# A change to a kernel

A Trainium2 kernel in raw Bass. Each change is traced through the code before it is run; then its result is given, and at the end why.

## The inputs

From the reference program:

~~~python
kernel_name = 'mk_flamingo_gated_d4_seqx_r8_4cd68b'
~~~

The reference program's inputs, by name, type and shape:

~~~text
x: float32 [16, 128, 128]
ctx_1024: float32 [16, 128, 128]
mask_1x1xSxS2_ik0: int32 [1, 1, 128, 128]
g_xattn: float32 [4]
g_ffn: float32 [4]
L0_ffn_Wr: float32 [128, 8]
L0_ffn_Wg: float32 [8, 128, 256]
L0_ffn_Wu: float32 [8, 128, 256]
L0_ffn_Wd: float32 [8, 256, 128]
L1_xattn_hW: float32 [128, 128]
L1_xattn_hb: float32 [128]
L1_xattn_cW: float32 [128, 128]
L1_xattn_cb: float32 [128]
L1_xattn_qW: float32 [128, 128]
L1_xattn_qb: float32 [128]
L1_xattn_kW: float32 [128, 128]
L1_xattn_kb: float32 [128]
L1_xattn_vW: float32 [128, 128]
L1_xattn_vb: float32 [128]
L1_xattn_oW: float32 [128, 128]
L1_xattn_ob: float32 [128]
L1_ffn_router_w: float32 [16, 128]
L1_ffn_bias: float32 [16]
L1_ffn_gate_w: float32 [16, 128, 128]
L1_ffn_up_w: float32 [16, 128, 128]
L1_ffn_down_w: float32 [16, 128, 128]
L1_ffn_sh_gate_w: float32 [128, 256]
L1_ffn_sh_up_w: float32 [128, 256]
L1_ffn_sh_down_w: float32 [256, 128]
L2_xattn_Wq: float32 [128, 128]
L2_xattn_bq: float32 [128]
L2_xattn_Wk: float32 [128, 128]
L2_xattn_bk: float32 [128]
L2_xattn_Wv: float32 [128, 128]
L2_xattn_bv: float32 [128]
L2_xattn_Wo: float32 [128, 128]
L2_xattn_bo: float32 [128]
L2_ffn_slot_init: float32 [64, 128]
L2_ffn_slot_scale: float32 [64, 1]
L2_ffn_w1: float32 [64, 256]
L2_ffn_b1: float32 [64]
L2_ffn_w2: float32 [64, 64]
L2_ffn_b2: float32 [64]
L2_ffn_gru_wih: float32 [384, 128]
L2_ffn_gru_whh: float32 [384, 128]
L2_ffn_gru_bih: float32 [384]
L2_ffn_gru_bhh: float32 [384]
L2_ffn_wv: float32 [128, 128]
L2_ffn_bv: float32 [128]
L2_ffn_wo: float32 [128, 128]
L2_ffn_bo: float32 [128]
L2_ffn_tau: float32 [1]
L3_xattn_w_q: float32 [128, 128]
L3_xattn_b_q: float32 [128]
L3_xattn_w_k: float32 [128, 128]
L3_xattn_b_k: float32 [128]
L3_xattn_w_v: float32 [128, 128]
L3_xattn_b_v: float32 [128]
L3_xattn_w_o: float32 [128, 128]
L3_xattn_b_o: float32 [128]
L3_ffn_gate_w: float32 [32, 128]
L3_ffn_gate_bias: float32 [32]
L3_ffn_w_gate: float32 [32, 64, 128]
L3_ffn_w_up: float32 [32, 64, 128]
L3_ffn_w_down: float32 [32, 128, 64]
L3_ffn_sh_gate: float32 [128, 128]
L3_ffn_sh_up: float32 [128, 128]
L3_ffn_sh_down: float32 [128, 128]
~~~

## The kernel

This version passes the check below. Parts that the changes do not touch are left out, as marked.

~~~python
from contextlib import ExitStack
import numpy as np
import concourse.bass as bass
from concourse import mybir
F32 = mybir.dt.float32
BF16 = mybir.dt.bfloat16
I32 = mybir.dt.int32
F32R = mybir.dt.float32r
ALU = mybir.AluOpType
ACT = mybir.ActivationFunctionType
AX = mybir.AxisListType
P = 128
# ... lines 13 to 29 left out
MOE = {
    1: dict(E=8, F=256, SH=0, K=2, GK=0),
    3: dict(E=16, F=128, SH=256, K=4, GK=2),
    7: dict(E=32, F=64, SH=128, K=8, GK=4),
# ... lines 34 to 39 left out
LAG = 8
GATES, UPS, ACTIVE, HIDDEN, BROADCAST = 2, 3, 3, LAG + 2, 6
MAIN = (1, 3, 4, 6, 7)
STEP = {p: NG * at for at, p in enumerate(MAIN)}
# ... lines 44 to 46 left out
SMALL = dict(
# ... lines 48 to 60 left out
CONST = dict(ident=(P, P), causal=(P, P), up=(P, 2 * P), rowmask=(P, HEAD_TILES))
def columns(table):
    at, n = {}, 0
    for name, (rows, cols) in table.items():
        at[name] = (rows, n, cols)
        n += cols
    return at, n
SMALL_AT, SMALL_N = columns(SMALL)
CONST_AT, CONST_N = columns(CONST)
FIRST_N = PHASES + MOE[1]["E"]
WIDE_AT = SMALL_AT["Wq4"][1]
class Place:
    def __init__(self):
        self.no, self.n0, self.r0, self.d0, self.k0 = {}, {}, {}, {}, {}
        n = r = d = k = 0
        for at, (p, m) in enumerate(MOE.items()):
            self.no[p], self.n0[p], self.r0[p], self.d0[p], self.k0[p] = NG * at, n, r, d, k
# ... lines 78 to 84 left out
PLACE = Place()
class Steps:
    def __init__(self, eng, sem):
        self.eng, self.sem, self.n = eng, sem, 0
    def add(self, instruction):
        instruction.then_inc(self.sem, 1)
        self.n += 1
        return self.n
    def settle(self, n=None):
        self.eng.wait_ge(self.sem, self.n if n is None else n)
# ... lines 95 to 99 left out
def build(nc, small_d, const_d, constb_d, x_d, ctx_d, mask_d, moe_d, out_d, wrow_d):
    with ExitStack() as ctx:
# ... lines 102 to 108 left out
        def sem(name):
            if name not in sems:
                sems[name] = ctx.enter_context(nc.semaphore(name))
            return sems[name]
# ... lines 113 to 124 left out
        def S(name, a=0, b=None):
            rows, at, cols = SMALL_AT[name]
            return small[0:rows, at + a:at + (cols if b is None else b)]
        def K(name):
            rows, at, cols = CONST_AT[name]
            return const[0:rows, at:at + cols]
# ... lines 131 to 166 left out
        def norm_stats(st, g):
            for j in range(GB):
                st.add(nc.vector.bn_stats(out=stats[:, j, :], in_=token_tile(g, j)))
            st.settle()
            for j in range(GB):
                st.add(nc.vector.bn_aggr(out=mv[:, j, :], in_=stats[:, j, :]))
            st.settle()
            nc.vector.tensor_scalar(var[:], mv[:, :, 1], LN_EPS, None, ALU.add).then_inc(sem("var_ready"), 1)
# ... lines 175 to 180 left out
        def finish_dve(dve, g, s):
            dve.wait_ge(sem("yt_ready"), s)
            nc.vector.tensor_tensor(X[:, bass.ds(g * TG, TG)], X[:, bass.ds(g * TG, TG)], T[:],
                                    ALU.add).then_inc(sem("x_updated"), 1)
            dve.wait_ge(sem("x_updated"), s)
        def finish_pe(pe, s):
            pe.wait_ge(sem("xhat_t_ready"), s + 1)
# ... lines 188 to 191 left out
        def norm_pe(pe, s, h):
            pe.wait_ge(sem("xhat_ready"), s + 1)
            if s > 1:
                pe.wait_ge(sem("x_updated"), s - 1)
# ... lines 196 to 198 left out
        def norm_act(act, s, h):
            act.wait_ge(sem("xt_ready"), s + 1)
            nc.scalar.copy(xhat_t[h][:], T[:]).then_inc(sem("xhat_t_ready"), 1)
        def result_act(act, p, s):
# ... lines 203 to 205 left out
            nc.scalar.activation(ysb[:], Y[:], ACT.Identity, bias=ybias[:, p:p + 1],
                                 scale=tgate[:, p:p + 1]).then_inc(sem("ysb_ready"), 1)
# ... lines 208 to 230 left out
        def p0_pe(pe):
# ... lines 232 to 237 left out
            def result(g):
# ... lines 239 to 249 left out
            result(0)
            result(1)
            norm_pe(pe, 0, 0)
            result(2)
            pe.wait_ge(sem("first_loaded"), 16)
            route_pe(pe, 1)
            result(3)
        def p0_dve(dve, st):
# ... lines 258 to 267 left out
            def apply(g):
                dve.wait_ge(sem("p0_rstd"), g + 1)
                for j in range(GB):
                    ins = v.tensor_scalar(xhat0[g][:, j * P:(j + 1) * P], token_tile(g, j),
                                          mv0[:, g, j, 0:1], rstd0[:, g, j:j + 1], ALU.subtract, ALU.mult)
                ins.then_inc(sem("p0_xhat"), 1)
# ... lines 274 to 279 left out
            def update(g):
                dve.wait_ge(sem("p0_out"), g + 1)
                x = X[:, g * TG:(g + 1) * TG]
                v.scalar_tensor_tensor(x, OUT0[g][:], tgate[:, 0:1], x, ALU.mult, ALU.add)\
                    .then_inc(sem("p0_updated"), 1)
                dve.wait_ge(sem("p0_updated"), g + 1)
# ... lines 286 to 288 left out
            apply(0)
            mask(0)
            apply(1)
# ... lines 292 to 294 left out
            update(0)
            norm_stats(st, 0)
            statistics(3)
            norm_apply(dve, 0, 0, 0)
            apply(2)
            mask(2)
            apply(3)
            mask(3)
            x_low_dve(dve, 1)
            update(1)
            update(2)
            for _ in route_dve(dve, st, 1):
                pass
            update(3)
        def p0_act(act):
# ... lines 310 to 316 left out
            scores_act(act, 1)
            for k in range(2):
                weights_hi(act, 1, 3, k)
        def p0_pool(pool, power):
# ... lines 321 to 329 left out
            power(0)
# ... lines 331 to 353 left out
        def setup_pe(pe, step):
            mm = nc.tensor.matmul
            if step == 0:
                pe.wait_ge(sem("weights_loaded"), 16)
                pe.wait_ge(sem("w_row_ready"), 1)
# ... lines 359 to 368 left out
            else:
                pe.wait_ge(sem("setup_read"), 2)
                pe.wait_ge(sem("logits_read"), PLACE.no[1] + 2)
# ... lines 372 to 378 left out
        def setup_dve(dve, st):
# ... lines 380 to 431 left out
            st.add(v.reciprocal(rtau[:], rtau[:]))
# ... lines 433 to 458 left out
        route = {}
        for p, m in MOE.items():
            E, NGR = m["E"], m["E"] // m["EG"]
            t = dict(
                vals=sb(f"vals{p}", [P, GB, E + 8 - m["K"]]), rep=sb(f"rep{p}", [P, GB, 8]),
                work=sb(f"work{p}", [P, GB, E + 8 - m["K"]]), m8=sb(f"m8_{p}", [P, GB, 8]),
                msk=sb(f"msk{p}", [P, GB, E]), sig=sb(f"sig{p}", [P, GB, E]),
                w=sb(f"w{p}", [P, GB, E]), tot=sb(f"tot{p}", [P, GB]), rec=sb(f"rec{p}", [P, GB]),
                comb=sb(f"comb{p}", [P, GB, E]))
            if not m["GK"]:
                t.update(r1=sb(f"r1_{p}", [P, GB, E]))
            if m["GK"]:
                t.update(
# ... lines 472 to 475 left out
            route[p] = t
# ... lines 477 to 492 left out
        def normed(dve, st, t, E, factor, eps):
# ... lines 494 to 498 left out
            st.add(v.reciprocal(t["rec"][:], t["tot"][:]))
# ... lines 500 to 503 left out
        def logits_of(p):
            return T[:, 0:GB * MOE[p]["E"]].rearrange("p (j e) -> p j e", j=GB)
        def route_top2(dve, st, p, g):
            m, t, v = MOE[p], route[p], nc.vector
            E, k = m["E"], PLACE.no[p] + g
            dve.wait_ge(sem("logits"), k + 1)
            v.tensor_copy(t["vals"][:, :, 0:E], logits_of(p)).then_inc(sem("logits_read"), 1)
            dve.wait_ge(sem("logits_read"), k + 1)
            yield
            yield from top_k(st, t["vals"], t["m8"], t["rep"], t["work"], m["K"])
            v.tensor_tensor(t["r1"][:], t["vals"][:, :, 0:E], t["m8"][:, :, 0:1].to_broadcast([P, GB, E]),
                            ALU.subtract).then_inc(sem("shifted"), 1)
            st.add(v.tensor_scalar(t["msk"][:], t["work"][:, :, 0:E], TAKEN, None, ALU.is_equal))
            st.settle()
            yield
            dve.wait_ge(sem("exp_ready"), k + 1)
            st.add(v.tensor_tensor(t["w"][:], t["sig"][:], t["msk"][:], ALU.mult))
            st.settle()
            yield from normed(dve, st, t, E, 1.0, 0.0)
        def route_groups(dve, st, p, g):
# ... lines 524 to 529 stand in the diff
            at = 0
            for d in (1, 2, 3):
                st.add(v.tensor_tensor(t["pair"][:, :, at:at + 4 - d], t["s"][:, :, 0:4 - d],
                                       t["s"][:, :, d:4], ALU.add))
                at += 4 - d
            st.settle()
            st.add(v.tensor_reduce(t["gv"][:, :, 0:NGR], t["pair"][:].rearrange("p (j n) e -> p j n e", j=GB),
                                   AX.X, ALU.max))
            st.settle()
            yield
# ... lines 540 to 560 left out
            st.add(v.tensor_tensor(t["w"][:], t["sig"][:], t["msk"][:], ALU.mult))
# ... lines 562 to 565 left out
        class Stream:
            def __init__(self, phases, ride):
                self.groups = [(p, g) for p in phases for g in range(NG)]
                self.first, self.chunks, self.at, self.ride = [], [], {}, {}
                for G, (p, g) in enumerate(self.groups):
                    self.first.append(len(self.chunks))
                    self.chunks += [(G, i) for i in range(MOE[p]["NC"])]
                self.n0 = PLACE.n0[phases[0]]
                end = len(self.groups) - 1
                for G, (p, g) in enumerate(self.groups):
                    NC = MOE[p]["NC"]
                    to = self.groups[G + 1][0] if G < end else None
                    if G == end:
                        table = dict(xt=1, query=3, key=6, value=9, result=LAG + 3) if ride else dict(result=LAG + 2)
# ... lines 580 to 586 stand in the diff
                        self.at[what, self.first[G] + i] = G
                    if G < end:
                        self.at["stats", self.first[G] + NC - 7] = G
                if ride:
                    for g in range(NG):
                        u = self.first[g + 1] + LAG + 4
                        for engine, table in RIDE.items():
                            for d, steps in table.items():
                                for what in steps:
# ... lines 596 to 602 left out
        RIDE = dict(
            pe={1: ("k",), 2: ("v",), 4: ("xt",), 5: ("q",), 6: ("score",), 10: ("turn",), 11: ("av",), 12: ("out",)},
            act={1: ("k",), 4: ("xt",), 5: ("q",), 7: ("exp",), 10: ("turn",)},
            dve={0: ("stats",), 2: ("v",), 3: ("apply",), 6: ("max",), 8: ("norm",), 11: ("add_q",), 12: ("update",)},
            pool={1: ("power",), 4: ("bias",)},
        )
        STREAMS = (Stream((1, 3), True), Stream((7,), False))
        def ride_pe(pe, g, what):
# ... lines 611 to 621 left out
            elif what == "xt":
# ... lines 623 to 635 left out
            elif what == "turn":
# ... lines 637 to 650 left out
        def ride_act(act, g, what):
# ... lines 652 to 654 left out
            elif what == "xt":
# ... lines 656 to 660 left out
            elif what == "exp":
                act.wait_ge(sem("ride_nb"), g + 1)
                for j in range(GB):
                    ins = nc.scalar.activation(pr2[:, tiles(j)], R[:, tiles(j)], ACT.Exp, bias=nb2[:, j:j + 1],
                                               scale=SCALE2, accum_out=rs2[:, j:j + 1])
# ... lines 666 to 669 left out
        def ride_dve(dve, st, g, what):
# ... lines 671 to 681 left out
            elif what == "apply":
# ... lines 683 to 695 left out
            elif what == "norm":
                dve.wait_ge(sem("ride_exp"), g + 1)
                st.add(v.reciprocal(ri2[:], rs2[:]))
# ... lines 699 to 710 left out
        def ride_pool(pool, g, what):
            gp = nc.gpsimd
            if what == "power":
# ... lines 714 to 724 left out
        def after_down(eng, p, g, i):
            if i == MOE[p]["NC"] - 1:
                eng.wait_ge(sem("y_ready"), STEP[p] + g + 1)
            else:
                eng.wait_ge(sem("down_mm"), PLACE.d0[p] + g * (MOE[p]["NC"] - 1) + i + 1)
        def route_pe(pe, p):
            pe.wait_ge(sem("xhat_t_ready"), STEP[p] + 1)
            for j in range(GB):
                ins = nc.tensor.matmul(logits_of(p)[:, j, :], xhat_t[0][:, j * P:(j + 1) * P], S(f"Wr{p}"),
                                       start=True, stop=True)
            ins.then_inc(sem("logits"), 1)
        def turn_pe(pe, p):
            pe.wait_ge(sem("comb_ready"), PLACE.no[p] + 1)
            for j in range(GB):
                ins = nc.tensor.transpose(T[0:MOE[p]["E"], j * P:(j + 1) * P], route[p]["comb"][:, j, :], ident)
            ins.then_inc(sem("turned"), 1)
        def x_high_act(act, p):
            act.wait_ge(sem("xhat_t_ready"), STEP[p] + 1)
            nc.scalar.copy(x_hi[0], xhat_t[0][:]).then_inc(sem("x_hi_ready"), 1)
        def scores_act(act, p, g=0):
            if MOE[p]["GK"]:
                act.wait_ge(sem("logits"), PLACE.no[p] + g + 1)
                nc.scalar.activation(route[p]["sig"][:], logits_of(p), ACT.Sigmoid)\
                    .then_inc(sem("logits_read"), 1)
            else:
                act.wait_ge(sem("shifted"), PLACE.no[p] + g + 1)
                nc.scalar.activation(route[p]["sig"][:], route[p]["r1"][:], ACT.Exp)\
                    .then_inc(sem("exp_ready"), 1)
        def turned_act(act, p, g=0):
            k = PLACE.no[p] + g
            act.wait_ge(sem("turned"), k + 1)
            if k:
                act.wait_ge(sem("w_stored"), 16 * k)
            nc.scalar.copy(w_row[0:MOE[p]["E"], :], T[0:MOE[p]["E"], :]).then_inc(sem("w_row_ready"), 1)
        def x_low_dve(dve, p):
            dve.wait_ge(sem("x_hi_ready"), PLACE.no[p] + 1)
            nc.vector.tensor_tensor(x_lo[0], xhat_t[0][:], x_hi[0].bitcast(F32), ALU.subtract)\
                .then_inc(sem("x_lo_ready"), 1)
        def route_dve(dve, st, p):
            return routing(dve, st, p, 0)
        def stream_down(pe, run, c):
# ... lines 766 to 777 left out
            else:
                pe.wait_ge(sem("weighted"), PLACE.r0[p] + g * m["NR"] + i - m["SHARED"] + 1)
# ... lines 780 to 783 left out
        def stream_pe(pe, run):
# ... lines 785 to 791 left out
            def logits(p, g):
                pe.wait_ge(sem("xhat_t_ready"), STEP[p] + g + 1)
                for j in range(GB):
                    ins = nc.tensor.matmul(logits_of(p)[:, j, :], xhat_t[g % 2][:, j * P:(j + 1) * P], S(f"Wr{p}"),
                                           start=True, stop=True)
                ins.then_inc(sem("logits"), 1)
            def turn(p, g):
                pe.wait_ge(sem("comb_ready"), PLACE.no[p] + g + 1)
                for j in range(GB):
                    ins = nc.tensor.transpose(T[0:MOE[p]["E"], j * P:(j + 1) * P], route[p]["comb"][:, j, :], ident)
                ins.then_inc(sem("turned"), 1)
# ... lines 803 to 807 left out
            def result(s):
# ... lines 809 to 812 left out
            for n in range(end + LAG - (REST if run is STREAMS[0] else 0)):
                if n < end:
                    G, i = run.chunks[n]
                    p, g = run.groups[G]
                    if i == 0:
                        pe.wait_ge(sem("x_lo_ready"), PLACE.no[p] + g + 1)
# ... lines 819 to 825 left out
                    if n >= UPS:
                        pe.wait_ge(sem("product_ready"), n0 + n - UPS + 1)
                    elif p == 1 and n == 2:
                        pe.wait_ge(sem("p0_updated"), 2)
                    product(B[GATES + n % UPS][:], 1, slice(at, at + P), x_hi[g % 2], x_lo[g % 2])\
                        .then_inc(sem("upper_mm"), 1)
                    if (p, n) == (1, 2):
                        turn(1, 0)
                    if p == 1 and n in SETUP_PE:
# ... lines 835 to 857 stand in the diff
                    compact_pe(pe, 4, 0, "q")
                if run.hook("key", n) is not None:
                    pe.wait_ge(sem("compact_lo_q"), 1)
                    compact_pe(pe, 4, 0, "k")
                if run.hook("value", n) is not None:
                    pe.wait_ge(sem("compact_lo_k"), 1)
                    values_pe(pe, 4, 0)
                G = run.hook("logits", n)
# ... lines 866 to 871 stand in the diff
                    p, g = run.groups[G]
                    if G + 1 == len(run.groups) and run is STREAMS[0]:
                        pe.wait_ge(sem("heads_v_ready"), 1)
                    elif G + 1 == len(run.groups):
                        pe.wait_ge(sem("w_row_ready"), PLACE.no[p] + g + 1)
                    else:
                        pe.wait_ge(sem("logits_read"), PLACE.no[p] + g + 2)
                    result(run.step(G))
                G = run.hook("turn", n)
                if G is not None:
                    p, g = run.groups[G + 1]
                    if run.step(G):
                        pe.wait_ge(sem("x_updated"), run.step(G))
                    else:
                        pe.wait_ge(sem("setup_read"), 3)
                    turn(p, g)
# ... lines 888 to 891 left out
        def stream_act(act, run):
            n0 = run.n0
            for n, (G, i) in enumerate(run.chunks):
                p, g = run.groups[G]
                if i == LAG and G > 0:
                    result_act(act, run.groups[G - 1][0], run.step(G) - 1)
                act.wait_ge(sem("gated_mm"), n0 + n + 1)
                if n >= ACTIVE:
                    act.wait_ge(sem("product_ready"), n0 + n - ACTIVE + 1)
# ... lines 901 to 912 stand in the diff
                    norm_act(act, s, s % 2)
                    if H + 1 < len(run.groups):
                        nc.scalar.copy(x_hi[s % 2], T[:]).then_inc(sem("x_hi_ready"), 1)
                for kq, what in (("q", "query"), ("k", "key")):
                    if run.hook(what, n - 1) is not None:
                        compact_act(act, 4, 0, kq)
                for late in (1, 4):
                    H = run.hook("logits", n - late)
                    if H is not None and late == (1 if MOE[run.groups[H + 1][0]]["GK"] else 4):
                        scores_act(act, *run.groups[H + 1])
                H = run.hook("turn", n - 1)
                if H is not None:
                    turned_act(act, *run.groups[H + 1])
# ... lines 926 to 934 left out
        for p, m in MOE.items():
            for k in range(PLACE.k0[p], PLACE.k0[p] + NG * m["NR"] // m["PER"]):
                LOADED[k] = LOADED.get(k - BROADCAST, 0) + 16 * max(1, P // m["F"])
        def tile_loaded(p, k):
            k += PLACE.k0[p]
            return sem(f"bcs_loaded{k % BROADCAST}"), LOADED[k]
        def moe_sp(sp, p, g, between=None):
            m, k0 = MOE[p], PLACE.no[p]
            NR, E, PER = m["NR"], m["E"], m["PER"]
            sp.wait_ge(sem("w_row_ready"), k0 + g + 1)
            sp.dma_start(wrow_d[k0 + g, 0:E, :], w_row[0:E, :]).then_inc(sem("w_stored"), 16)
            sp.wait_ge(sem("w_stored"), 16 * (k0 + g + 1))
            for r in range(NR // PER):
                k = g * NR // PER + r
                loaded, _ = tile_loaded(p, k)
                first = PLACE.k0[p] + k
                if first >= BROADCAST:
                    sp.wait_ge(sem("weighted"), FREED[first - BROADCAST])
                to = bcs[first % BROADCAST]
# ... lines 954 to 959 left out
                for step, q in (between or {}).get(r, ()):
# ... lines 961 to 964 left out
                    elif step == "upper":
                        sp.wait_ge(sem("upper_mm"), PLACE.n0[1] + 3 * MOE[1]["NC"] + min(PIECES[3][q][1], MOE[1]["NC"]))
# ... lines 967 to 978 left out
        for p, m in MOE.items():
            for k in range(NG * m["NR"] // m["PER"]):
                FREED[PLACE.k0[p] + k] = PLACE.r0[p] + m["PER"] * (k + 1)
        def stream_pool(pool, run):
            n0 = run.n0
            gp = nc.gpsimd
            def power(s):
                pool.wait_ge(sem("var_ready"), s + 1)
                gp.tensor_tensor(rstd[:], var[:], minus_half[:], ALU.pow).then_inc(sem("rstd_ready"), 1)
            def apply(s, js):
                pool.wait_ge(sem("rstd_ready"), s + 2)
                for j in js:
                    ins = gp.tensor_scalar(xhat[s % 2][:, j * P:(j + 1) * P], token_tile(s % NG, j),
                                           mv[:, j, 0:1], rstd[:, j:j + 1], ALU.subtract, ALU.mult)
                if GB - 1 in js:
                    ins.then_inc(sem("xhat_ready"), 1)
            power(run.step(1))
            apply(run.step(1), range(GB))
            for n, (G, i) in enumerate(run.chunks):
                p, g = run.groups[G]
                m = MOE[p]
                if i >= m["SHARED"]:
# ... lines 1001 to 1004 left out
                    gp.tensor_tensor(hid[(n0 + n) % HIDDEN], hid[(n0 + n) % HIDDEN],
                                     bcs[(PLACE.k0[p] + r // m["PER"]) % BROADCAST], ALU.mult)\
                        .then_inc(sem("weighted"), 1)
                H = run.hook("stats", n - 1)
                if H is not None and run.step(H) + 2 < LAST:
                    power(run.step(H) + 2)
                for j in range(GB):
                    H = run.hook("stats", n - 2 - j)
                    if H is not None and run.step(H) + 2 < LAST:
                        apply(run.step(H) + 2, (j,))
                for g, what in run.rides("pool", n):
                    ride_pool(pool, g, what)
                if run is STREAMS[0] and G + 1 == len(run.groups) and 11 <= i < 11 + HEAD_TILES:
                    one_head_pool(pool, 4, 0, 0, (i - 11,))
                if run is STREAMS[0] and n in SPLIT_POOL:
                    weights_lo(pool, gp, 3, *SPLIT_POOL[n], "w_lo3")
        def stream_dve(dve, st, run):
            n0 = run.n0
            st.restart()
            if run is STREAMS[0]:
# ... lines 1025 to 1032 stand in the diff
                if i == 0:
                    st.restart()
                dve.wait_ge(sem("sg_ready"), n0 + n + 1)
                dve.wait_ge(sem("upper_mm"), n0 + n + 1)
                up = B[GATES + n % UPS]
                if n >= HIDDEN:
                    before = run.chunks[n - HIDDEN]
                    after_down(dve, *run.groups[before[0]], before[1])
                nc.vector.tensor_tensor(hid[(n0 + n) % HIDDEN], sg[(n0 + n) % ACTIVE], up[:], ALU.mult)\
# ... lines 1042 to 1053 stand in the diff
                if run.hook("value", n - 1) is not None:
                    values_dve(dve, 4, 0)
                if p == 1 and n in (1, 2, 3, 4):
                    weights_lo(dve, nc.vector, 1, 2 + (n - 1) // 2, (n - 1) % 2, "w_lo1_dve")
                if p == 1 and n in SETUP_DVE:
                    next(setup, None)
                H = run.hook("xt", n - 1)
                if H is not None and H + 1 < len(run.groups):
                    h = run.step(H + 1) % 2
                    dve.wait_ge(sem("x_hi_ready"), PLACE.no[run.groups[0][0]] + H + 2)
                    nc.vector.tensor_tensor(x_lo[h], T[:], x_hi[h].bitcast(F32), ALU.subtract)\
                        .then_inc(sem("x_lo_ready"), 1)
                H = run.hook("logits", n - 1)
                if H is not None:
                    pieces = routing(dve, st, *run.groups[H + 1])
                next(pieces, None)
                H = run.hook("result", n)
# ... lines 1071 to 1073 left out
                H = run.hook("stats", n)
                if H is not None and run.step(H) + 2 < LAST:
                    norm_stats(st, (run.step(H) + 2) % NG)
# ... lines 1077 to 1098 left out
        SCALEH = float(DK) ** -0.5
# ... lines 1100 to 1115 left out
        def compact_pe(pe, p, g, kq):
            s0, e, _, _ = runs(p)
            if kq == "q":
                pe.wait_ge(sem("xhat_t_ready"), s0 + g + 1)
# ... lines 1120 to 1188 left out
        def divided_dve(dve, st, p, q):
# ... lines 1190 to 1194 left out
            st.add(v.reciprocal(rden[:, 0:n], back[:, :, DK]))
# ... lines 1196 to 1219 left out
        def heads_turned_act(act, p, g):
            _, e, _, _ = runs(p)
            act.wait_ge(sem("heads_oT_mm"), e + g + 1)
            nc.scalar.copy(oT[:], T[:]).then_inc(sem("heads_oT_ready"), 1)
        def output_pe(pe, p, g):
            _, e, _, _ = runs(p)
            pe.wait_ge(sem("heads_oT_ready"), e + g + 1)
# ... lines 1227 to 1229 left out
        CYCLES = 2 * NG
        ALL = CYCLES * NU
        S4 = STEP[4]
        FIRST = dict(rows=4, key=8, query=10, result=12, value=14)
        LATER = dict(rows=10, key=8, query=11, result=13, value=4)
        SLOT_STEPS = dict(
            mm=((1, "sv", 3), (2, "xt", 2), (2, "y", 3), (3, "hid", 2), (4, "yt", 3), (5, "logit", 2), (10, "in", 2),
                (12, "gx", 2), (13, "gn", 2), (14, "at", 2)),
            act=((1, "sv", 3), (2, "xt", 2), (2, "ysb", 3), (3, "hid", 2), (7, "exp", 2), (13, "rz", 2), (14, "at", 2),
                 (15, "n", 2)),
            dve=((0, "hn", 3), (1, "xhat", 2), (4, "x", 3), (6, "shift", 2), (8, "al", 2), (11, "gi", 2),
                 (12, "rzx", 2), (14, "nx", 2)))
        SLOT_COUNT = {}
        for e, steps in SLOT_STEPS.items():
            at = 0
            for c in range(2, 3 + NG):
                for t, what, d in steps:
                    if 0 <= c - d < NG:
                        at += 1
# ... lines 1249 to 1256 stand in the diff
            def score(u):
                c, t = divmod(u, NU)
                p, g = group(c)
                a, j = divmod(t, GB)
                w, q = width(p, a), u // GB
                if j == 0:
                    pe.wait_ge(sem("heads_k_each"), q + 1)
                    pe.wait_ge(sem(f"heads_q{a}"), 16 * COPIES * (c + 1))
                if u >= 2:
# ... lines 1266 to 1280 left out
            def turn(u):
                w = unit_width(u)
                pe.wait_ge(sem("heads_es_ready"), u + 1)
                if u:
                    pe.wait_ge(sem("heads_pt_ready"), u)
                else:
                    pe.wait_ge(sem("product_ready"), len(STREAMS[0].chunks))
                for i in range(4 * w // P):
                    c = slice(i * P, (i + 1) * P)
                    ins = nc.tensor.transpose(PT[:, c], es[u % 2][:, c], ident)
                ins.then_inc(sem("heads_pt_mm"), 1)
# ... lines 1292 to 1304 left out
                        val = vc[g % 2][:, j * (HEADS // 4) + 2 * (a - 2) + i // 2, :]
                    else:
                        val = vh[g % 2][:, j * HEADS + 4 * a + i, :]
                    ins = mm(PV[a % 2][VW * i:VW * (i + heads), j * w:(j + 1) * w], val,
                             pt[u % 2][:, i // heads * w:(i // heads + 1) * w], start=True, stop=True)
                ins.then_inc(sem("heads_pv_mm"), 1)
            def rows(c):
                if c == 0:
                    pe.wait_ge(sem("x_updated"), S4 - 1)
# ... lines 1314 to 1320 stand in the diff
                ins.then_inc(sem("xt_ready"), 1)
            def result(c):
                pe.wait_ge(sem("ysb_ready"), S4 + c)
# ... lines 1324 to 1330 stand in the diff
            for n in range(ALL + 3):
                c, t = divmod(n, NU)
                if n < ALL:
                    score(n)
                if 0 <= n - 1 < ALL:
                    shift(n - 1)
                if c < CYCLES:
                    at = steps_of(c)
                    p, g = group(c)
                    if t == 4 and 3 <= c < 3 + NG:
                        pe.wait_ge(sem("x_updated"), S4 + c - 1)
                        result5_pe(pe, c - 3)
                    if t == 6 and c > NG:
# ... lines 1344 to 1350 stand in the diff
                            pe.wait_ge(sem("up_ready"), c - NG)
                        elif c >= 3:
                            pe.wait_ge(*slots_done("dve", "x", c - 3))
                        elif c == 2:
                            pe.wait_ge(sem("x_updated"), S4 + 1)
                        else:
                            pe.wait_ge(sem("heads_v_ready"), 2)
                        heads_turned_pe(pe, *group(c - 1))
                    if t == at["key"] and c + 1 < CYCLES:
                        if c:
                            pe.wait_ge(sem("heads_oT_ready"), c)
                        else:
                            pe.wait_ge(sem("xhat_t_ready"), S4 + 2)
                        compact_pe(pe, *group(c + 1), "k")
                    if t == at["rows"]:
                        rows(c)
                    if t == at["query"] and c + 1 < CYCLES:
# ... lines 1368 to 1370 left out
                    if t == 9 and c > 0:
                        output_pe(pe, *group(c - 1))
                    if t == at["result"]:
                        result(c)
                    if t == at["value"] and c + 1 < CYCLES:
                        if c == 0:
                            pe.wait_ge(sem("x_updated"), S4)
                        elif 3 <= c < 3 + NG:
                            pe.wait_ge(*slots_done("act", "ysb", c - 3))
# ... lines 1380 to 1388 stand in the diff
                if 0 <= n - 3 < ALL:
                    weigh(n - 3)
                for q in (n // GB - 2, n // GB - 3):
                    if 0 <= q < ALL // GB and back_at(q) == n:
                        if q % QUADS == 2 and 3 <= c <= 2 + NG:
                            pe.wait_ge(*slots_done("act", "at", c - 3))
                        elif q % QUADS == 3 and c + 1 < CYCLES:
                            pe.wait_ge(sem("heads_v_ready"), c + 2)
                        back_pe(pe, group(q // QUADS)[0], q % (QUADS * NG))
                if n < REST:
                    stream_down(pe, STREAMS[0], len(STREAMS[0].chunks) - REST + n)
        def heads_act(act):
            for n in range(ALL + 3):
                c, t = divmod(n, NU)
                if c < CYCLES:
                    at = steps_of(c)
                    if t == 7 and c > 0:
                        heads_turned_act(act, *group(c - 1))
                    if t == at["key"] and c + 1 < CYCLES:
                        compact_act(act, *group(c + 1), "k")
                    if t == at["rows"]:
# ... lines 1410 to 1415 stand in the diff
                        result_act(act, group(c - 1)[0], S4 + c - 1)
                    slots_act(act, c, t)
                if n == REST + 2:
                    result_act(act, 3, S4 - 1)
                if n < ALL:
                    w = unit_width(n)
                    act.wait_ge(sem("shift_mm"), n + 1)
                    if n >= 2:
                        act.wait_ge(sem("heads_pt_mm"), n - 1)
                    nc.scalar.activation(es[n % 2][0:w, 0:4 * w], SC[n % 2][0:w, 0:4 * w], ACT.Exp,
                                         scale=SCALEH).then_inc(sem("heads_es_ready"), 1)
                u = n - 1
                if 0 <= u < ALL:
                    w = unit_width(u)
                    act.wait_ge(sem("heads_pt_mm"), u + 1)
                    if u == 0:
                        act.wait_ge(sem("product_ready"), len(STREAMS[0].chunks))
                    if u >= 2:
                        act.wait_ge(sem("heads_pv_mm"), u - 1)
                    nc.scalar.copy(pt[u % 2][:, 0:4 * w * w // P].rearrange("p (i q) -> p i q", q=w),
                                   PT[:, 0:4 * w].rearrange("p (i q) -> p i q", q=P)[:, :, 0:w])\
                        .then_inc(sem("heads_pt_ready"), 1)
# ... lines 1438 to 1444 stand in the diff
            sp.wait_ge(sem("compact_hi_q"), c + 1)
            sp.wait_ge(sem("compact_lo_q"), c + 1)
            if c:
                sp.wait_ge(sem("heads_score_mm"), NU * (c - 1) + GB * (a + 1))
            for k in range(COPIES):
                part = comp_hi["q"] if k < 2 else comp_lo["q"]
                sp.dma_start(qh[a][32 * k:32 * (k + 1), :].bitcast(F32), part[32 * a:32 * (a + 1), :].bitcast(F32))\
                    .then_inc(sem(f"heads_q{a}"), 16)
        def key_sp(sp, p, g, a):
# ... lines 1454 to 1463 left out
        def heads_sp(sp):
# ... lines 1465 to 1469 left out
            for c in range(1, CYCLES):
# ... lines 1471 to 1479 left out
                if c == 1:
                    sp.wait_ge(sem("y_ready"), S4)
# ... lines 1482 to 1499 left out
        def heads_pool(pool):
            def power(s):
                pool.wait_ge(sem("var_ready"), s + 1)
                nc.gpsimd.tensor_tensor(rstd[:], var[:], minus_half[:], ALU.pow).then_inc(sem("rstd_ready"), 1)
            def power5(f):
                pool.wait_ge(sem("var5_ready"), f + 1)
                nc.gpsimd.tensor_tensor(rstd5[:], var5[:], minus_half[:], ALU.pow).then_inc(sem("rstd5_ready"), 1)
            after_down(pool, 3, NG - 1, HID_EARLY)
            one_head_pool(pool, 4, 0, 1, (0,))
            power(S4 + 1)
# ... lines 1510 to 1522 stand in the diff
                    one_head_pool(pool, *group(c + 1), 1)
        def heads_dve(dve, st):
            v = nc.vector
            def apply(s):
                dve.wait_ge(sem("rstd_ready"), s + 2)
                for j in range(GB):
                    ins = v.tensor_scalar(xhat[s % 2][:, tiles(j)], token_tile(s % NG, j),
                                          mv[:, j, 0:1], rstd[:, j:j + 1], ALU.subtract, ALU.mult)
                ins.then_inc(sem("xhat_ready"), 1)
            def divide(n):
# ... lines 1533 to 1538 stand in the diff
                if t == 0:
                    st.restart()
                w = unit_width(n)
                dve.wait_ge(sem("heads_score_mm"), n + 1)
                v.tensor_reduce(mxh[n % 2][0:w, :], SC[n % 2][0:w, 0:4 * w].rearrange("p (i k) -> p i k", i=4),
                                AX.X, ALU.max).then_inc(sem("max_ready"), 1)
                if n == 0:
                    norm_stats(st, 1)
                if n == 2:
                    apply(S4 + 1)
                if t == 0 and c == 1:
                    v.memset(h5[SLOT_HID:SLOT_HID + 1, :], 1.0).then_inc(sem("ones_ready5"), 1)
                if t == 6 and c > NG:
                    upsample_dve(dve, c - 1 - NG)
                if t == at["key"] + 1 and c + 1 < CYCLES:
                    compact_dve(dve, *group(c + 1), "k")
                if t == at["query"] + 1 and c + 1 < CYCLES:
                    compact_dve(dve, *group(c + 1), "q")
                if t == at["result"]:
                    finish_dve(dve, (c + NG - 1) % NG, S4 + c)
                if t == at["value"] and c + 1 < CYCLES:
# ... lines 1560 to 1571 stand in the diff
            return bcs[i][0:rows, 0:cols]
        xhat5, xhat_t5, ysb5 = bank5(0), bank5(1), bank5(2)
        h5 = bank5(3, SLOT_HID + 1)
        at5, sv5 = bank5(4, SLOTS), bank5(5, SLOTS)
        lg5, wk5, e5, al5, ws5, gi5 = (area4.at_tile(i, [P, 2, NS])[:, h, :] for i in (3, 4, 8) for h in range(2))
        lg5, wk5, e5, al5 = (a.rearrange("p (j s) -> p j s", j=GB) for a in (lg5, wk5, e5, al5))
        rz5 = x_hi0.rearrange("p (c s) -> p c s", c=2)
        hn5 = x_lo0[:, 0:NS]
        t5 = sb("t5", [P, NS])
        m85 = sb("m85", [P, GB, 8])
# ... lines 1582 to 1595 left out
        def slots_pe(pe, c, t):
# ... lines 1597 to 1616 left out
            if t == 3 and f is not None:
                pe.wait_ge(*slots_done("act", "xt", f))
# ... lines 1619 to 1644 left out
        def slots_act(act, c, t):
# ... lines 1646 to 1649 left out
            if t == 2 and f is not None:
                act.wait_ge(*slots_done("mm", "xt", f))
                nc.scalar.copy(xhat_t5, Z[:]).then_inc(sem("slots_act"), 1)
            if t == 2 and old is not None:
# ... lines 1654 to 1656 left out
                nc.scalar.activation(ysb5, Y[:], ACT.Identity, bias=ybias[:, 5:6], scale=tgate[:, 5:6])\
# ... lines 1658 to 1664 left out
            elif t == 7:
                act.wait_ge(*slots_done("dve", "shift", f))
                nc.scalar.activation(e5, e5, ACT.Exp, scale=rtau[:]).then_inc(sem("slots_act"), 1)
            elif t == 13:
                act.wait_ge(*slots_done("dve", "rzx", f))
                nc.scalar.activation(rz5, rz5, ACT.Tanh, scale=0.5).then_inc(sem("slots_act"), 1)
# ... lines 1671 to 1676 left out
        def slots_dve(dve, st, c, t):
# ... lines 1678 to 1719 left out
            elif t == 8:
                dve.wait_ge(*slots_done("act", "exp", f))
# ... lines 1722 to 1728 left out
                st.add(v.reciprocal(rec5[:], tot5[:]))
# ... lines 1730 to 1732 left out
            elif t == 10:
# ... lines 1734 to 1736 left out
                st.add(v.reciprocal(ws5, ws5))
# ... lines 1738 to 1763 left out
        def _(sp):
# ... lines 1765 to 1785 left out
            for g in range(NG):
                sp.wait_ge(sem("x_updated"), LAST - NG + 1 + g)
# ... lines 1788 to 1791 left out
        def _(pool):
            gp = nc.gpsimd
            gp.memset(minus_half[:], -0.5).then_inc(sem("rstd_ready"), 1)
            for p, m in MOE.items():
                t = route[p]
# ... lines 1797 to 1808 left out
            def power(s):
                pool.wait_ge(sem("var_ready"), s + 1)
                gp.tensor_tensor(rstd[:], var[:], minus_half[:], ALU.pow).then_inc(sem("rstd_ready"), 1)
            p0_pool(pool, power)
# ... lines 1813 to 1830 left out
        def _(pe):
# ... lines 1832 to 1838 left out
            pe.wait_ge(sem("x_updated"), LAST - 1)
# ... lines 1840 to 1855 left out
def packed(table, at, n, arrays):
    out = np.zeros((P, n), np.float32)
    for name, (rows, start, cols) in at.items():
        out[0:rows, start:start + cols] = arrays[name]
    return out
def constants():
# ... lines 1862 to 1870 left out
    return dict(ident=np.eye(P, dtype=np.float32), causal=np.triu(np.ones((P, P), np.float32)),
                up=up2.reshape(P, 2 * P), rowmask=rowmask)
def layout(**inputs):
# ... lines 1874 to 1880 left out
    small = dict(
# ... lines 1882 to 1912 left out
    arrays = dict(
# ... lines 1914 to 1937 left out
~~~

## The check

Each version is built for the chip and then run in the instruction-level simulator with its race detector on. The run must end, and the outputs must be finite and agree with the reference within bounds. A version can fail by a data race, a semaphore race, a deadlock, NaN or inf, wrong values, a read of memory that it has not written, or a refusal by the build. The simulator fills memory that was never written with NaN and refuses most reads of bytes that still belong to an earlier tile.

## Change 1, to the kernel above

~~~diff
--- before.py
+++ after.py
@@ -524,6 +524,11 @@
             m, t, v = MOE[p], route[p], nc.vector
             E, NGR = m["E"], m["E"] // m["EG"]
             dve.wait_ge(sem("logits_read"), PLACE.no[p] + g + 1)
+            if (p, g) == (7, 0):
+                st.add(v.tensor_scalar(t["sig"][:], t["sig"][:], 1.0, None, ALU.add))
+                st.settle()
+                st.add(v.reciprocal(t["sig"][:], t["sig"][:]))
+                st.settle()
             st.add(v.tensor_tensor(t["s"][:].rearrange("p (j n) e -> p j (n e)", j=GB), t["sig"][:],
                                    S(f"rb{p}").unsqueeze(1).to_broadcast([P, GB, E]), ALU.add))
             st.settle()
@@ -580,7 +585,7 @@
                     else:
                         table = dict(xt=1, logits=4, result=LAG + 3, turn=NC - 2 if MOE[to]["GK"] else NC - 3)
                     if (p, g) == (7, 0):
-                        table.update(xt=7, logits=9)
+                        table.update(xt=1, logits=6)
                     if (p, g) == (1, 0):
                         table = dict(xt=8, logits=10, turn=NC)
                     for what, i in table.items():
@@ -835,23 +840,24 @@
                         setup_pe(pe, SETUP_PE.index(n))
                     if (p, n) == (7, 0):
                         back_pe(pe, 6, QUADS * NG - 1)
-                    elif (p, n) == (7, 1):
-                        pe.wait_ge(sem("logits_read"), PLACE.no[7] + 1)
+                    elif (p, n) == (7, 3):
+                        pe.wait_ge(sem("x_lo_ready"), PLACE.no[7] + 2)
                         upsample_pe(pe, NG - 1)
-                    elif (p, n) == (7, 2):
+                    elif (p, n) == (7, 4):
                         pe.wait_ge(sem("up_ready"), NG)
                         heads_turned_pe(pe, 6, NG - 1)
-                    elif (p, n) == (7, 3):
+                    elif (p, n) == (7, 5):
                         output_pe(pe, 6, NG - 1)
-                    elif (p, n) == (7, 5):
-                        turn(7, 0)
                 G = run.hook("xt", n)
                 if G is not None and run.step(G) + 1 < LAST:
                     s = run.step(G)
                     if s == 0:
                         pe.wait_ge(sem("setup_read"), 2)
                     p, g = run.groups[G]
-                    pe.wait_ge(sem("w_row_ready"), PLACE.no[p] + g + 1)
+                    if (p, g) == (7, 0):
+                        pe.wait_ge(sem("x_updated"), s)
+                    else:
+                        pe.wait_ge(sem("w_row_ready"), PLACE.no[p] + g + 1)
                     normed(s + 1)
                 if run.hook("query", n) is not None:
                     pe.wait_ge(sem("wide_loaded"), 16)
@@ -866,6 +872,8 @@
                 if G is not None:
                     p, g = run.groups[G + 1]
                     pe.wait_ge(sem("x_lo_ready"), PLACE.no[p] + g + 1)
+                    if (p, g) == (7, 1):
+                        pe.wait_ge(sem("heads_oT_ready"), CYCLES)
                     logits(p, g)
                 G = run.hook("result", n)
                 if G is not None:
@@ -901,12 +909,10 @@
                 nc.scalar.activation(sg[(n0 + n) % ACTIVE], B[n % GATES][:], ACT.Silu).then_inc(sem("sg_ready"), 1)
                 if (p, n) == (1, 1):
                     turned_act(act, 1)
-                elif (p, n) == (7, 2):
+                elif (p, n) == (7, 4):
                     heads_turned_act(act, 6, NG - 1)
-                elif (p, n) == (7, 4):
+                elif (p, n) == (7, 6):
                     result_act(act, 6, run.step(0) - 1)
-                elif (p, n) == (7, 6):
-                    turned_act(act, 7)
                 H = run.hook("xt", n - 1)
                 if H is not None and run.step(H) + 1 < LAST:
                     s = run.step(H) + 1
@@ -1025,8 +1031,7 @@
                 norm_stats(st, 1)
                 pieces = iter(())
             else:
-                pieces = route_dve(dve, st, 7)
-                next(pieces)
+                pieces = iter(())
             setup = setup_dve(dve, st)
             for n, (G, i) in enumerate(run.chunks):
                 p, g = run.groups[G]
@@ -1042,12 +1047,8 @@
                     .then_inc(sem("product_ready"), 1)
                 if (p, n) == (7, 0):
                     divided_dve(dve, st, 6, QUADS * NG - 1)
-                elif (p, n) == (7, 1):
+                elif (p, n) == (7, 3):
                     upsample_dve(dve, NG - 1)
-                elif (p, n) == (7, 4):
-                    norm_stats(st, 1)
-                if (p, g) == (7, 0):
-                    next(pieces, None)
                 for kq, what in (("q", "query"), ("k", "key")):
                     if run.hook(what, n - 2) is not None:
                         compact_dve(dve, 4, 0, kq)
@@ -1249,8 +1250,10 @@
                         SLOT_COUNT[e, what, c - d] = at
         def slots_done(e, what, f):
             return sem(f"slots_{e}"), SLOT_COUNT[e, what, f]
+        FINAL = dict(rows=1, key=8, query=11, result=15, value=4)
+        ROUTE = dict(low=2, logits=3, exp=4, first=5, turn=12, row=13)
         def steps_of(c):
-            return LATER if c else FIRST
+            return FIRST if c == 0 else LATER if c + 1 < CYCLES else FINAL
         def heads_pe(pe):
             mm = nc.tensor.matmul
             pe.wait_ge(sem("constb_loaded"), 16)
@@ -1314,7 +1317,7 @@
                 elif c + 1 < CYCLES:
                     pe.wait_ge(sem("compact_lo_k"), c + 2)
                 else:
-                    pe.wait_ge(sem("heads_oT_ready"), c)
+                    pe.wait_ge(sem("x_updated"), S4 + c - 1)
                 pe.wait_ge(sem("xhat_ready"), S4 + c + 2)
                 for j in range(GB):
                     ins = nc.tensor.transpose(T[:, tiles(j)], xhat[(c + 1) % 2][:, tiles(j)], ident)
@@ -1324,7 +1327,7 @@
                 if c + 1 < CYCLES:
                     pe.wait_ge(sem("compact_lo_q"), c + 2)
                 else:
-                    pe.wait_ge(sem("xhat_t_ready"), S4 + c + 2)
+                    pe.wait_ge(sem("w_row_ready"), PLACE.no[7] + 1)
                 for j in range(GB):
                     ins = nc.tensor.transpose(T[:, tiles(j)], ysb[:, tiles(j)], ident)
                 ins.then_inc(sem("yt_ready"), 1)
@@ -1344,7 +1347,7 @@
                         if c < 3 + NG:
                             pe.wait_ge(*slots_done("dve", "x", c - 3))
                         else:
-                            pe.wait_ge(sem("x_updated"), S4 + c - 1)
+                            pe.wait_ge(sem("logits_read"), PLACE.no[7] + 1)
                         upsample_pe(pe, c - 1 - NG)
                     if t == 7 and c > 0:
                         if c > NG:
@@ -1380,9 +1383,11 @@
                         else:
                             pe.wait_ge(sem("heads_osb_ready"), QUADS * (c - 1) + 3)
                         values_pe(pe, *group(c + 1))
-                    if t == 15 and c + 1 == CYCLES:
-                        pe.wait_ge(sem("x_updated"), S4 + c)
+                    if t == ROUTE["logits"] and c + 1 == CYCLES:
                         route_pe(pe, 7)
+                    if t == ROUTE["turn"] and c + 1 == CYCLES:
+                        pe.wait_ge(sem("heads_oT_ready"), c)
+                        turn_pe(pe, 7)
                     slots_pe(pe, c, t)
                 if 0 <= n - 2 < ALL:
                     turn(n - 2)
@@ -1410,6 +1415,12 @@
                         norm_act(act, S4 + c + 1, (c + 1) % 2)
                         if c + 1 == CYCLES:
                             x_high_act(act, 7)
+                    if t == ROUTE["exp"] and c + 1 == CYCLES:
+                        act.wait_ge(sem("logits"), PLACE.no[7] + 1)
+                        nc.scalar.activation(route[7]["sig"][:], logits_of(7), ACT.Exp, scale=-1.0)\
+                            .then_inc(sem("logits_read"), 1)
+                    if t == ROUTE["row"] and c + 1 == CYCLES:
+                        turned_act(act, 7)
                     if t == at["query"] and c + 1 < CYCLES:
                         compact_act(act, *group(c + 1), "q")
                     if t == 9 and c > 0:
@@ -1438,7 +1449,6 @@
                 q = (n - 6) // GB
                 if n % GB == 2 and 0 <= q < ALL // GB:
                     os_act(act, group(q // QUADS)[0], q % (QUADS * NG))
-            scores_act(act, 7)
         def query_sp(sp, p, g, a):
             _, e, _, eu = runs(p)
             c = e + g
@@ -1510,13 +1520,15 @@
             one_head_pool(pool, 4, 0, 1, (1, 2, 3))
             for c in range(CYCLES):
                 one_head_pool(pool, *group(c), 2)
-                if c:
+                if c and c + 1 < CYCLES:
                     power(S4 + c + 1)
                 one_head_pool(pool, *group(c), 3)
                 if c >= NG:
                     weights_both(pool, 7, c - NG)
                 if c + 1 < CYCLES:
                     one_head_pool(pool, *group(c + 1), 0)
+                if c + 2 == CYCLES:
+                    power(S4 + CYCLES)
                 if 1 <= c <= NG:
                     power5(c - 1)
                 if c + 1 < CYCLES:
@@ -1533,6 +1545,7 @@
                 for q in (n // GB - 2, n // GB - 3):
                     if 0 <= q < ALL // GB and back_at(q) + 1 == n:
                         divided_dve(dve, st, group(q // QUADS)[0], q % (QUADS * NG))
+            pieces = route_dve(dve, st, 7)
             for n in range(ALL):
                 c, t = divmod(n, NU)
                 at = steps_of(c)
@@ -1560,12 +1573,20 @@
                     values_dve(dve, *group(c + 1))
                 slots_dve(dve, st, c, t)
                 divide(n)
-                if t == 5 and c:
+                if t == 5 and 0 < c < CYCLES - 1:
                     norm_stats(st, (c + 1) % NG)
-                if t == 9 and c:
+                if t == 9 and 0 < c < CYCLES - 1:
                     apply(S4 + c + 1)
-                if t == 12 and c + 1 == CYCLES:
+                if t == 10 and c + 2 == CYCLES:
+                    norm_stats(st, 0)
+                if t == 14 and c + 2 == CYCLES:
+                    apply(S4 + CYCLES)
+                if t == ROUTE["low"] and c + 1 == CYCLES:
                     x_low_dve(dve, 7)
+                if t >= ROUTE["first"] and c + 1 == CYCLES:
+                    next(pieces, None)
+                if t == 14 and c + 1 == CYCLES:
+                    norm_stats(st, 1)
             divide(ALL + 1)
         NS = GB * SLOTS
         def bank5(i, rows=P, cols=TG):
~~~

### Trace

1. Hunks in order.
 - `route_groups`: for (7,0), add 1 and reciprocal in place on `sig`.
 - `Stream` table for (7,0): `xt=1, logits=6` in place of 7 and 9.
 - `stream_pe`: the tail of (6, NG-1) moves to n=3, 4, 5; `turn(7,0)` goes; the `xt` hook for (7,0) waits on `x_updated` instead of `w_row_ready`; the logits of (7,1) also wait on `heads_oT_ready`.
 - `stream_act`: turned heads at n=4, `result_act(act, 6, run.step(0) - 1)` at n=6, `turned_act(act, 7)` goes.
 - `stream_dve`: empty `pieces`, upsample at n=3, `norm_stats(st, 1)` goes.
 - Heads: `FINAL` and `ROUTE` tables. The last cycle does rows at t=1, logits at 3, exp at 4, turn at 12, row at 13 and result at 15, with new waits around T.
 - `heads_pool` and `heads_dve`: power and statistics for step 16 move to cycle CYCLES-2.

2. Numbers. Phase 0 runs `result(0)` to `result(3)` with four `xhat0` groups, so NG = 4 fits, and CYCLES = 2*NG = 8. `STEP = {p: NG * at ...}` over (1,3,4,6,7) gives 0, 4, 8, 12, 16; S4 = 8 and LAST is 20. Units t run to 15.

3. `sig` arithmetic. ACT writes exp(-x) and increments `logits_read`. DVE passes `dve.wait_ge(sem("logits_read"), PLACE.no[p] + g + 1)`, adds 1, settles, takes the reciprocal, settles. That is the sigmoid, and both same-engine read-after-writes are fenced by `st.settle()`; the Trainium skill warns that Vector order alone does not make those safe. The operands are SBUF fp32, so the arithmetic is sound.

4. Does the moved `norm_stats(st, 0)` at c=6, t=10 overwrite `var` while GpSimd still reads it? The previous reader is `power(15)`. `apply(15)` at t=9 waits for `rstd_ready` 17, which `power(15)` posts, so that read is over. X of group 0 got its phase 6 update at c=5, t=13 (`finish_dve` with g = (5+3)%4 = 0). The data is the right data.

5. Does `power(16)` on GpSimd come early enough for `apply(S4 + CYCLES)` at c=6, t=14? It follows head 3 of cycle 6 and head 0 of cycle 7. DVE's key compaction at t=9 and query compaction at t=12 precede t=14. The waits inside `one_head_pool` are left out, so the exact condition cannot be read; nothing printed shows a cycle here. In `xhat[0]`, the last reader was `rows(5)`, which PE issues before `result(5)`, whose `yt_ready` DVE awaited at c=5.

6. T in cycle 7. `rows(7)` waits `x_updated` S4+6 = 14, given by the finish at c=6, t=13. The logits at t=3 come after `xhat_t_ready` 17, the ACT copy that reads T. But `x_low_dve` and `x_high_act` read `xhat_t[0]`, not T, so T is free. Upsample at t=6 waits `logits_read`; the turned heads wait `up_ready`; `turn_pe` waits `heads_oT_ready` 7; `result(7)` waits `w_row_ready` 9. Each user of T follows the reader before it.

7. How far has `x_updated` counted when the heads end? `finish_dve(dve, g, s)` waits `yt_ready` at s, increments once, then waits `x_updated` at s. The heads call it with `S4 + c`. At c=0 it closes step 7 (`result_act(act, 3, S4 - 1)`) and reaches 8. At c=7, t=15, it reaches 15, closing step 14, group (6,2). Step k therefore brings the count to k+1. The final stores agree: `LAST - NG + 1 + g` is 17 for g=0, step 16.

8. Now the new wait in `stream_pe` for stream 1, with n=0 first: PE does chunk 0 and `back_pe(pe, 6, ...)`. At n=1, `run.hook("xt", 1)` gives G=0, since the table now holds xt=1. Then `s = run.step(G)`. What is `run.step(0)`? Its body is left out, but `result_act(act, 6, run.step(0) - 1)` uses it minus one for group (6,3), step 15, matching the heads' `result_act(act, group(c - 1)[0], S4 + c - 1)`; and `if s == 0` identifies the first step of stream 0. So s = 16, and 17 < LAST lets the hook run.

9. The line then is `pe.wait_ge(sem("x_updated"), s)`, a wait for 16. By step 7 the count is 15 at best. Who makes the sixteenth increment? The finish of step 15, group (6,3). Its chain is upsample at n=3, `heads_turned_pe` at n=4, `output_pe(pe, 6, NG - 1)` at n=5, `result_act` on ACT at n=6, and the transpose by the `result` hook at n = LAG+3 = 11. All the PE parts stand after n=1 on the same in-order PE stream.

10. Could something else supply the increment? Phase 0 uses `p0_updated`, the phase 5 slots use `slots_dve`, and the stored-output waits account for exactly one per main step. Could ACT run ahead to its n=6? It first does `act.wait_ge(sem("gated_mm"), n0 + n + 1)` for n=2 onward, and PE has not issued the gate matmul of chunk 2. ACT stops there, so `ysb_ready` 16 never appears and DVE cannot finish step 15. The old `xt` wait on `w_row_ready` 9 was met by work outside this chain. With other NG the result is the same: 4*NG is awaited while the heads leave 4*NG - 1.

11. Remaining places. `upsample_pe` at n=3 waits `x_lo_ready` PLACE.no[7]+2, which needs the very `xt` transposes that are stuck. The extra `heads_oT_ready` CYCLES before the logits at n=6 would be met by ACT at n=4, had the loop got there. `norm_stats(st, 1)` at c=7, t=14 serves `power(17)` with `var_ready` 18, in sequence.

12. Weighing. Steps 3 to 6 show no printed fault before stream 1. Steps 8 to 10 give a certain stop on every schedule: PE at n=1 of the phase 7 stream waits for an update that depends on PE's own instructions at n=3, 4, 5 and 11. The forecast is a deadlock.

Verdict before the run: it deadlocks (chance of passing: 4 in 100).

### Result

The version deadlocked.

~~~text
DeadlockException: Deadlock detected!
simulate(): machine quiescent with 9 timeline(s) still parked — deadlock:
  Core 0: DVE waits for ACT, ACT waits for PE, PE waits for DVE.
  Core 0: DVE is stuck at I-11312 (EventSemaphore, just before kernel.py:1046): sg_ready (Sem182) is 138 and must be >= 139. ACT I-3626 (Activation, kernel.py:909) would add 1, but ACT is stuck at it; 65 more instructions would add to it.
  Core 0: ACT is stuck at I-3626 (Activation, kernel.py:909): gated_mm (Sem181) is 138 and must be >= 139. PE I-8293 (Matmult, kernel.py:729) would add 1, but comes 7 instructions after I-8285, where PE is stuck; 65 more instructions would add to it.
  Core 0: PE is stuck at I-8285 (EventSemaphore, just before kernel.py:811): x_updated (Sem150) is 15 and must be >= 16. DVE I-11391 (TensorTensor, kernel.py:183) would add 1, but comes 54 instructions after I-11312, where DVE is stuck; 4 more instructions would add to it.
  Core 0: SP is stuck at I-788 (DMACopy, kernel.py:962): weighted (Sem126) is 129 and must be >= 130. PL I-1771 (TensorTensor, kernel.py:1011) would add 1, but PL is stuck at it; 62 more instructions would add to it.
  Core 0: PL is stuck at I-1771 (TensorTensor, kernel.py:1011): product_ready (Sem162) is 138 and must be >= 139. DVE I-11313 (TensorTensor, kernel.py:1046) would add 1, but 
~~~

## Trying a fix

Steps 9 and 10 of the trace found this fault: PE's `x_updated` stands at 15 against 16 in the `xt` hook. T only has to be free of `result(7)`, whose `finish_dve` makes increment 15. The repair waits for `s - 1`, keeping the early `xt`.

~~~diff
--- before.py
+++ after.py
@@ -856,5 +856,5 @@
                     p, g = run.groups[G]
                     if (p, g) == (7, 0):
-                        pe.wait_ge(sem("x_updated"), s)
+                        pe.wait_ge(sem("x_updated"), s - 1)
                     else:
                         pe.wait_ge(sem("w_row_ready"), PLACE.no[p] + g + 1)
~~~

Increment 15 comes from the heads' last `finish_dve`, the reader of T before these transposes. Next, `x_lo_ready` 10 releases the upsample, `up_ready` 4 the turned heads, `heads_oT_ready` 8 the logits, and `logits_read` 10 the result at n=11, which brings `x_updated` to 16. The remaining risk is storage: `x_hi[1]` and `x_lo[1]` are now written before the tail of (6, NG-1), and their allocation is left out. A pass is likely. Chance of passing: 83 in 100.

The patched version passed the check.

The run confirms that a wait for 15 lets the early `xt` hook through, and that the stream then finishes with the outputs in bounds and no race found; the patched version was not run on a chip. The patch cures the fault and gives up no part of the change. The storage risk in the forecast rested on left-out allocations, and the run shows no fault there. The moved hunks were tested only together.

## Why change 1 failed

A wait that guards a buffer has to be ordered after the buffer's last earlier reader, and it must not depend on later instructions of the waiting engine. Before the change, the hook at n=7 waited for `w_row_ready`, posted by ACT's copy of `T` in `turned_act(act, 7)` at n=6. With that copy moved into the heads, the last reader is DVE's addition there.

The hook's `normed(s + 1)` works on step 17, whose input was updated by step 13, a count of 14.

A chip would hang too: by the code PE, DVE and ACT wait on one another in a circle, and the Trainium skill's page on debugging hangs lists an unsatisfiable set of semaphore waits as a cause.

The trace in hindsight. Steps 7 to 10 decided it, and the message prints the cycle they describe.

Step 8 inferred that `run.step(0)` is 16 from `result_act(act, 6, run.step(0) - 1)`, its body being left out; "must be >= 16" confirms it. Step 5 left the waits inside `one_head_pool` open. The patched version keeps the moved `power(S4 + CYCLES)` and passed, so the simulator found no cycle there.

Step 11's wait on `x_lo_ready` was only a consequence of the same stop, and it stands unchanged in the patched version.

To carry over. When a wait moves earlier in an in-order engine stream or is given a new semaphore or count, find the instruction that makes the awaited increment, and check that it does not depend, through any engine, on later instructions of the waiting engine.
